# A change to a kernel

A Trainium2 kernel in Tile for eight cores. Each change is traced through the code before it is run; then its result is given, and at the end why.

## The inputs

From the reference program:

~~~python
kernel_name = 'mk_prb_d1_jaxref_r8_58dbd1'
~~~

The reference program's inputs, by name, type and shape, before any split over the cores:

~~~text
L0_attn_x: bfloat16 [16, 512, 128]
L0_attn_ln_g: bfloat16 [128]
L0_attn_ln_b: bfloat16 [128]
L0_attn_Wq: bfloat16 [128, 128]
L0_attn_bq: bfloat16 [128]
L0_attn_Wk: bfloat16 [128, 128]
L0_attn_bk: bfloat16 [128]
L0_attn_Wv: bfloat16 [128, 128]
L0_attn_bv: bfloat16 [128]
L0_ffn_router_w: bfloat16 [8, 128]
L0_ffn_expert_bias: bfloat16 [8]
L0_ffn_w1: bfloat16 [8, 256, 128]
L0_ffn_w3: bfloat16 [8, 256, 128]
L0_ffn_w2: bfloat16 [8, 128, 256]
L0_ffn_sw1: bfloat16 [2, 256, 128]
L0_ffn_sw3: bfloat16 [2, 256, 128]
L0_ffn_sw2: bfloat16 [2, 128, 256]
~~~

## The kernel

This version passes the check below. Parts that the changes do not touch are left out, as marked.

~~~python
import ml_dtypes
import numpy as np
from concourse import mybir
import concourse.bass as bass
F32 = mybir.dt.float32
BF = mybir.dt.bfloat16
I32 = mybir.dt.int32
U32 = mybir.dt.uint32
AF = mybir.ActivationFunctionType
ALU = mybir.AluOpType
AX = mybir.AxisListType
# ... lines 12 to 17 stand in the diff
    p = np.arange(128)
    ident = np.eye(128)
    blockones = (p[:, None] // 8 == np.arange(16)[None, :]).astype(np.float64)
    sel = np.zeros((128, 64))
# ... lines 22 to 28 stand in the diff
    place = np.zeros((128, 4, 128))
    spare = np.zeros((128, 4))
    for i in h:
        place[i, i % 4, spare_row[i]] = 1.0
# ... lines 33 to 39 stand in the diff
    out = outs[0]
    x = ins["L0_attn_x"]
# ... lines 42 to 80 stand in the diff
        bv = sb.tile([128, 128], BF, name="bv")
        nc.gpsimd.dma_start(
            out=bv[:], in_=ins["L0_attn_bv"][:].rearrange("(o p) -> o p", o=1).to_broadcast([128, 128])
        )
        rw_n = sb.tile([8, 128], BF, name="rw_n")
        nc.gpsimd.dma_start(out=rw_n[:], in_=ins["L0_ffn_router_w"][:, :])
# ... lines 87 to 90 left out
        epsc = sb.tile([128, 1], F32, name="epsc")
        nc.vector.memset(epsc[:, 0:1], EPS)
        onesb = sb.tile([128, 128], BF, name="onesb")
        nc.vector.memset(onesb[:], 1.0)
        kg = sb.tile([128, 4, 2, 512], BF, name="kg")
        vp = sb.tile([128, 2, 4, 16, 32], BF, name="vp")
        def clear_v(b, eng):
            eng.memset(vp[:, b].rearrange("p k h c -> p (k h c)").bitcast(F32), 0.0)
            eng.memset(vp[:, b, :, :, 8:9], 1.0)
        clear_v(0, nc.vector)
        warm = sb.tile([128, 2], F32, name="warm")
        nc.scalar.activation(warm[:, 0:1], epsc[:, 0:1], AF.Sqrt)
        bc = lambda ap, sh: ap.to_broadcast(sh)
        mv = sb.tile([128, 2, 4, 2], F32, name="mv")
        rs = sb.tile([128, 2, 2, 4], F32, name="rs")
        xn = sb.tile([128, 2, 4, 128], BF, name="xn")
        xb = sb.tile([128, 2, 4, 128], BF, name="xb")
        xnT = sb.tile([128, 2, 512], BF, name="xnT")
        xaT = sb.tile([128, 2, 512], BF, name="xaT")
        sts = sb.tile([128, 2, 4, 6], F32, name="sts")
        def stat(b, j):
            nc.vector.bn_stats(sts[:, b, j], x_sb[:, b, j])
        def aggr(b, j):
            nc.vector.bn_aggr(mv[:, b, j], sts[:, b, j])
        ve = sb.tile([128, 2, 2, 4], F32, name="ve")
        mhalf = sb.tile([128, 8], F32, name="mhalf")
        nc.vector.memset(mhalf[:], -0.5)
        def var_eps(b, kind):
            if kind:
                nc.vector.tensor_scalar(ve[:, b, 1], mv[:, b, :, 1], 1.0 + EPS, EPS * EPS, ALU.mult, ALU.add)
            else:
                nc.vector.tensor_scalar(ve[:, b, 0], mv[:, b, :, 1], EPS, None, ALU.add)
        def rstd_pow(out_, in_):
            nc.gpsimd.tensor_tensor(out_, in_, mhalf[:, 0 : in_.shape[1]], ALU.pow)
        nmr = sb.tile([128, 2, 4], F32, name="nmr")
        def norm_rows(b, kind, js=range(4)):
# ... lines 127 to 133 stand in the diff
                else:
                    nc.gpsimd.tensor_scalar(
                        dst[:, b, j], x_sb[:, b, j], rstd, nmr[:, kind, j : j + 1], ALU.mult, ALU.add
# ... lines 137 to 182 stand in the diff
        kc = sb.tile([128, 2, 512], BF, name="kc")
        nkb = sb.tile([128, 2], F32, name="nkb")
# ... lines 185 to 199 stand in the diff
            nc.vector.tensor_scalar(
# ... lines 201 to 206 stand in the diff
                if (b, g) == (0, 0):
                    nc.vector.tensor_scalar(
                        kg[:, g, b], kT[:, b], nkb[:, b : b + 1], kmask[:, g : g + 1], ALU.add, ALU.mult
                    )
                else:
                    nc.gpsimd.tensor_scalar(kg[:, g, b], kc[:, b], kmask[:, g : g + 1], 0.0, ALU.mult, ALU.add)
        def v_part(b, tag):
            pv = psB.tile([128, 4, 128], F32, name="pv", tag=tag)
            for kt in range(4):
                nc.tensor.matmul(
                    pv[:, kt], lhsT=xaT[:, b, kt * 128 : kt * 128 + 128], rhs=wqkv[:, 2], start=True, stop=True
                )
            ps["v", b] = pv
        def v_evac(b):
            nc.vector.tensor_tensor(
                vp[:, b, :, :, 0:8],
                ps["v", b][:].rearrange("p k (h d) -> p k h d", d=8),
                bc(bv[:].rearrange("p (h d) -> p h d", d=8).unsqueeze(1), [128, 4, 16, 8]),
                ALU.add,
# ... lines 226 to 232 stand in the diff
        def router_mm(tag):
            rwT = rt["rwT"]
            lp = rt["lp"] = psB.tile([128, 9, 8], F32, name="lp", tag=tag)
            for t in range(8):
                lhs = xrT[:, t // 4].rearrange("d (p j) -> d j p", j=4)[:, t % 4]
                nc.tensor.matmul(lp[:, t], lhsT=lhs, rhs=rwT[:], start=True, stop=True)
            nc.tensor.matmul(lp[:, 8], lhsT=onesb[:], rhs=rwT[:], start=True, stop=True)
        def router_steps():
            lp = rt["lp"]
            S = [128, 8, 8]
# ... lines 243 to 246 left out
            t1 = sb.tile(S, F32, name="t1")
# ... lines 248 to 265 left out
            yield
            df = rt["df"] = sb.tile([128, 8], F32, name="df")
            nc.vector.tensor_tensor(df[:], mx[:, :, 0], mx[:, :, 1], ALU.subtract)
            for t in range(8):
                nc.vector.max_index(ix[:, t], mx[:, t], lg[:, t])
            yield
# ... lines 272 to 311 stand in the diff
        def squares(b):
            nc.gpsimd.tensor_tensor(sq[:, 0, b], qT[:, b], qT[:, b], ALU.mult)
            nc.gpsimd.tensor_tensor(sq[:, 1, b], kc[:, b], kc[:, b], ALU.mult)
        def bound_mm(tag):
            np_ = psB.tile([128, 8, 2, 16], F32, name="np", tag=tag)
            for t in range(8):
                for i in range(2):
                    nc.tensor.matmul(
                        np_[:, t, i],
                        lhsT=sq[:, i, t // 4, (t % 4) * 128 : (t % 4) * 128 + 128],
# ... lines 322 to 326 left out
        def bound_a():
            bd["nm"] = sb.tile([128, 32], F32, name="nm")
            nc.vector.tensor_reduce(bd["nm"][:], bd["np"][:].rearrange("p t i h -> p (i h) t"), op=ALU.max, axis=AX.X)
        def bound_b(tag):
            tp = psB.tile([32, 128], F32, name="nmT", tag=tag)
            nc.tensor.transpose(tp[:], bd["nm"][:], identf)
            bd["cm"] = sb.tile([32, 1], F32, name="cm32")
            nc.vector.tensor_reduce(bd["cm"][:], tp[:], op=ALU.max, axis=AX.X)
        def bound_c(tag):
            rp = psB.tile([1, 32], F32, name="rowp", tag=tag)
            nc.tensor.matmul(rp[:], lhsT=bd["cm"][:], rhs=identf[0:32, 0:32], start=True, stop=True)
            row = sb.tile([1, 32], F32, name="row")
            nc.vector.tensor_copy(row[:], rp[:])
            nc.vector.tensor_tensor(row[:, 0:16], row[:, 0:16], row[:, 16:32], ALU.mult)
            bm = sb.tile([1, 1], F32, name="bm")
            nc.vector.tensor_reduce(bm[:], row[:, 0:16], op=ALU.max, axis=AX.X)
            nc.vector.tensor_scalar(flag[:], bm[:], SAFE_BOUND * SAFE_BOUND, None, ALU.is_le)
        def true_max():
# ... lines 345 to 360 left out
            for b in range(2):
                cp = psB.tile([16, 4, 128], BF, name="cmp", tag="m0")
# ... lines 363 to 365 left out
            for g in range(4):
                nc.vector.tensor_scalar(kg[:, g], kg[:, g], spare[:, g : g + 1], None, ALU.add)
                for b in range(2):
                    pl = psB.tile([128, 512], F32, name="pl", tag="m1")
                    nc.tensor.matmul(
                        pl[:],
                        lhsT=place[0:16, g],
                        rhs=cmt[:, b].rearrange("h q t -> h (q t)"),
                        start=True,
                        stop=True,
                    )
                    qd = qT[:, b] if g == 0 else qx[:, g - 1, b]
                    nc.vector.scalar_tensor_tensor(qd, qd, kept[:, g : g + 1], pl[:], ALU.mult, ALU.add)
        outt = sb.tile([128, 2, 4, 4, 4, 8], BF, name="outt")
        yall = sb.tile([128, 2, 4, 4, 4, 8], F32, name="yall")
        ptiles, avt = {}, {}
        groups = [(b, qh, g) for b in range(2) for qh in range(2) for g in range(4)]
# ... lines 383 to 426 stand in the diff
                avt[G] = psB.tile([128, 512], F32, name="av", tag="m0")
            av = avt[G]
            if G >= 12:
                g = halves(G, kp)[1]
                for kt in range(4):
                    for jp in jps:
                        for i in range(2):
                            j = 2 * jp + i
                            nc.tensor.matmul(
# ... lines 436 to 440 left out
                                skip_group_check=True,
                            )
                return
            for k2 in range(2):
                kt = 2 * kp + k2
# ... lines 446 to 457 left out
        def av_evac(G, cols=slice(0, 256)):
            avss[G] = wk.tile([128, 256], BF, name="avs")
            nc.vector.tensor_copy(avss[G][:, cols], avt[G][:, cols])
        def finish_half(G, tag, kps=(0, 1)):
# ... lines 462 to 464 left out
            ypb = psB.tile([128, 512], F32, name="yp", tag=tag)
# ... lines 466 to 495 left out
        def finish(G, tag="m1"):
# ... lines 497 to 501 left out
            ypb = psB.tile([128, 512], F32, name="yp", tag=tag)
# ... lines 503 to 517 left out
        def last_add(qp, g0, g1):
            r = slice(64 * qp, 64 * qp + 64)
            merge = lambda ap: ap[r, 1, 2:4].rearrange("p q j g d -> p (q j) (g d)")[:, :, 8 * g0 : 8 * g1]
            nc.vector.tensor_tensor(
                merge(outt),
                merge(yall),
                base[r, 1, 2:4].rearrange("p q (j e) -> p (q j) e", j=4)[:, :, 8 * g0 : 8 * g1],
                ALU.add,
            )
        every = sb.tile([128, 4, 8, 256], BF, name="every")
        def send(c, r=slice(0, 128)):
# ... lines 529 to 540 left out
            with tc.collective(replica_groups=[list(range(8))], shared_outs=[got], sems=1, stream=name) as cc:
                (recv,) = cc.sems
                inc = cc.remote_dma_broadcast_einops(got, src, remote_sem=recv, repeat="R p f -> S p R f")
# ... lines 544 to 548 left out
        def send_last():
# ... lines 550 to 552 left out
            with tc.collective(replica_groups=[list(range(8))], shared_outs=got, sems=2, stream="last") as cc:
                incs = [
                    cc.remote_dma_broadcast_einops(g, s, remote_sem=sem, repeat="R p f -> S p R f")
# ... lines 556 to 563 left out
        A, B = "m0", "m1"
        with tc.manual_schedule(engines={E.PE, E.Activation, E.DVE, E.Pool, E.SP}):
            def keep_warm(n, pool, tag):
                wm = pool.tile([128, 512], F32, name="wm", tag=tag)
                for i in range(n):
                    nc.tensor.matmul(
                        wm[:].rearrange("p (a c) -> p a c", a=4),
                        lhsT=onesb[:],
                        rhs=onesb[:].unsqueeze(1).to_broadcast([128, 4, 128]),
                        start=True,
# ... lines 574 to 736 stand in the diff
            weighted_direct(yp2, 0, 1)
            finish_half(14, A)
            yp3 = psS.tile([128, 512], F32, name="yp3", tag="S")
            weighted_direct(yp3, 1, 0)
            weighted_direct(yp3, 1, 1)
            normalize(yp2, last, 2, 1, between=lambda: last_add(1, 0, 2))
            normalize(yp3, last, 3, 1, between=lambda: last_add(1, 2, 3))
            last_add(1, 3, 4)
            send_last()
~~~

## The check

Each version is built for the chip and then run in the instruction-level simulator with its race detector on. The run must end, and the outputs must be finite and agree with the reference within bounds. A version can fail by a data race, a semaphore race, a deadlock, NaN or inf, wrong values, a read of memory that it has not written, or a refusal by the build. The simulator fills memory that was never written with NaN and refuses most reads of bytes that still belong to an earlier tile. Tile gives a tile its slot at its first write; tiles of one tag take their slots in the order in which the code first writes them, while other ready work may be reordered; a deadlock over slots is found when the kernel is built.

## Change 1, to the kernel above

~~~diff
--- before.py
+++ after.py
@@ -12,6 +12,7 @@
 EPS = 1e-5
 SHIFT = 60.0
 SAFE_BOUND = 132.0
+NT = 23
 def input_shard_spec():
     return {"L0_attn_x": (("core_a", "core_b", "hbm"), None, None)}
 def _consts():
@@ -22,7 +23,9 @@
     for j in range(4):
         for c in range(9):
             sel[32 * j + c, 16 * j + c] = 1.0
-    bfc = np.concatenate([ident, blockones, sel], axis=1).astype(ml_dtypes.bfloat16)
+    before = (p[:, None] < p[None, :]).astype(np.float64)
+    row = np.tile(p[None, :].astype(np.float64), (128, 1))
+    bfc = np.concatenate([ident, blockones, sel, before, row], axis=1).astype(ml_dtypes.bfloat16)
     mk = (p[:, None] % 32 // 8 == np.arange(4)[None, :]).astype(np.float32)
     h = np.arange(16)
     spare_row = 32 * (h // 4) + 8 * ((h % 4 + 1) % 4)
@@ -33,7 +36,12 @@
         spare[spare_row[i], i % 4] = 1.0
     bfc = np.concatenate([bfc, place.reshape(128, 512).astype(ml_dtypes.bfloat16)], axis=1)
     iota = np.tile(np.arange(8, dtype=np.float32)[None, :], (128, 1))
-    fc = np.concatenate([mk, iota, np.eye(128), spare, 1.0 - spare], axis=1).astype(np.float32)
+    e = np.arange(8)
+    before8 = np.tile((e[None, :] < e[:, None]).astype(np.float32).reshape(1, 64), (128, 1))
+    iota24 = np.tile(np.arange(24, dtype=np.float32)[None, :], (128, 1))
+    fc = np.concatenate(
+        [mk, iota, np.eye(128), spare, 1.0 - spare, before8, p[:, None], iota24], axis=1
+    ).astype(np.float32)
     return bfc, fc
 def kernel(tc, ins, outs):
     nc = tc.nc
@@ -42,39 +50,47 @@
     bfc_np, fc_np = _consts()
     bfc_d = nc.inline_tensor(bfc_np, name="bf_consts")
     fc_d = nc.inline_tensor(fc_np, name="f_consts")
-    cw_d = nc.dram_tensor("cw_dram", [8, 1024], BF)
+    xn_d = nc.dram_tensor("xn_dram", [1024, 128], BF)
+    y_d = nc.dram_tensor("y_dram", [128 * NT, 128], F32)
     with tc.sbuf_pool(name="sb", bufs=1) as sb, tc.sbuf_pool(name="work", bufs=2) as wk, tc.sbuf_pool(
-        name="pp", bufs=9
+        name="pp", bufs=20
     ) as pp, tc.psum_pool(name="psS", bufs=3) as psS, tc.psum_pool(name="psB", bufs=1) as psB:
         x_sb = sb.tile([128, 2, 4, 128], BF, name="x_sb")
         for b in range(2):
             nc.sync.dma_start(out=x_sb[:, b], in_=x[b].rearrange("(p j) d -> p j d", p=128))
-        bfc = sb.tile([128, 720], BF, name="bfc")
+        bfc = sb.tile([128, 976], BF, name="bfc")
         nc.scalar.dma_start(out=bfc[:, 0:208], in_=bfc_d[:, 0:208])
-        fc = sb.tile([128, 148], F32, name="fc")
+        fc = sb.tile([128, 237], F32, name="fc")
         ident, blk, sel = bfc[:, 0:128], bfc[:, 128:144], bfc[:, 144:208]
-        place = bfc[:, 208:720].rearrange("p (g m) -> p g m", g=4)
+        before, row128 = bfc[:, 208:336], bfc[:, 336:464]
+        before8, pcol, iota24 = fc[:, 148:212], fc[:, 212:213], fc[:, 213:237]
+        place = bfc[:, 464:976].rearrange("p (g m) -> p g m", g=4)
         spare, kept = fc[:, 140:144], fc[:, 144:148]
         kmask, iota8, identf = fc[:, 0:4], fc[:, 4:12], fc[:, 12:140]
-        w1T = sb.tile([128, 20, 128], BF, name="w1T")
-        w3T = sb.tile([128, 20, 128], BF, name="w3T")
-        w2T = sb.tile([128, 2, 10, 128], BF, name="w2T")
+        w1s = sb.tile([128, 4, 128], BF, name="w1s")
+        w3s = sb.tile([128, 4, 128], BF, name="w3s")
+        w2s = sb.tile([128, 2, 2, 128], BF, name="w2s")
+        wcat = sb.tile([128, 3, 16, 128], BF, name="wcat")
+        w2r = sb.tile([128, 2, 8, 128], BF, name="w2r")
+        wt = sb.tile([128, NT, 3, 2, 128], BF, name="wt")
         xrT = sb.tile([128, 2, 512], BF, name="xrT")
         wqkv = sb.tile([128, 3, 128], BF, name="wqkv")
         def tload(dst, src):
             nc.sync.dma_start(out=dst, in_=src, transpose=True)
-        tload(w1T[:, 16:20].rearrange("p t h -> p (t h)"), ins["L0_ffn_sw1"].rearrange("e h d -> (e h) d"))
-        tload(xrT[:].rearrange("p b t -> p (b t)"), x.rearrange("b t d -> (b t) d"))
-        tload(w1T[:, 0:8].rearrange("p t h -> p (t h)"), ins["L0_ffn_w1"][0:4].rearrange("e h d -> (e h) d"))
+        tload(w1s[:].rearrange("p t h -> p (t h)"), ins["L0_ffn_sw1"].rearrange("e h d -> (e h) d"))
         for i, n in enumerate(("L0_attn_Wq", "L0_attn_Wk", "L0_attn_Wv")):
             nc.sync.dma_start(out=wqkv[:, i], in_=ins[n][:, :])
+        tload(xrT[:].rearrange("p b t -> p (b t)"), x.rearrange("b t d -> (b t) d"))
         nc.sync.dma_start(out=fc[:], in_=fc_d[:, :])
-        tload(w1T[:, 8:16].rearrange("p t h -> p (t h)"), ins["L0_ffn_w1"][4:8].rearrange("e h d -> (e h) d"))
-        tload(w3T[:, 16:20].rearrange("p t h -> p (t h)"), ins["L0_ffn_sw3"].rearrange("e h d -> (e h) d"))
-        tload(w3T[:, 0:16].rearrange("p t h -> p (t h)"), ins["L0_ffn_w3"].rearrange("e h d -> (e h) d"))
-        tload(w2T[:, :, 8:10].rearrange("p a e d -> p a (e d)"), ins["L0_ffn_sw2"].rearrange("e d h -> (e d) h"))
-        tload(w2T[:, :, 0:8].rearrange("p a e d -> p a (e d)"), ins["L0_ffn_w2"].rearrange("e d h -> (e d) h"))
-        nc.sync.dma_start(out=bfc[:, 208:720], in_=bfc_d[:, 208:720])
+        nc.sync.dma_start(out=bfc[:, 208:464], in_=bfc_d[:, 208:464])
+        def late_loads():
+            tload(wcat[:, 0].rearrange("p t h -> p (t h)"), ins["L0_ffn_w1"].rearrange("e h d -> (e h) d"))
+            tload(wcat[:, 1].rearrange("p t h -> p (t h)"), ins["L0_ffn_w3"].rearrange("e h d -> (e h) d"))
+            tload(w2r[:].rearrange("p a e d -> p a (e d)"), ins["L0_ffn_w2"].rearrange("e d h -> (e d) h"))
+            nc.sync.dma_start(out=wcat[:, 2].rearrange("p (e a) d -> p a e d", a=2), in_=w2r[:])
+            tload(w3s[:].rearrange("p t h -> p (t h)"), ins["L0_ffn_sw3"].rearrange("e h d -> (e h) d"))
+            tload(w2s[:].rearrange("p a e d -> p a (e d)"), ins["L0_ffn_sw2"].rearrange("e d h -> (e d) h"))
+            nc.sync.dma_start(out=bfc[:, 464:976], in_=bfc_d[:, 464:976])
         vecs = sb.tile([128, 3], BF, name="vecs")
         for i, n in enumerate(("L0_attn_ln_g", "L0_attn_ln_b", "L0_attn_bq")):
             nc.gpsimd.dma_start(out=vecs[:, i : i + 1], in_=ins[n][:].rearrange("(p o) -> p o", o=1))
@@ -127,7 +143,7 @@
             dst = (xn, xb)[kind]
             for j in js:
                 rstd = rs[:, b, kind, j : j + 1]
-                if b == 0 or (kind == 1 and j < 2):
+                if b == 0:
                     nc.vector.tensor_scalar(
                         dst[:, b, j], x_sb[:, b, j], mv[:, b, j, 0:1], rstd, ALU.subtract, ALU.mult
                     )
@@ -137,46 +153,140 @@
                     )
         tps = {}
         def norm_t(b, kind, tag):
-            tp = tps[b, kind] = psB.tile([128, 512], BF, name="tp", tag=tag)
+            tp = tps[b, kind] = bank(tag, BF, "tp")
             for j in range(4):
                 nc.tensor.transpose(tp[:, j * 128 : j * 128 + 128], (xn, xb)[kind][:, b, j], ident)
         def norm_evac(b, kind):
             if kind == 0:
-                nc.vector.tensor_copy(xnT[:, b], tps[b, 0][:])
+                if b == 0:
+                    nc.scalar.activation(xnT[:, b], tps[b, 0][:], AF.Copy)
+                else:
+                    nc.vector.tensor_copy(xnT[:, b], tps[b, 0][:])
             else:
                 nc.vector.tensor_scalar(xaT[:, b], tps[b, 1][:], vecs[:, 0:1], vecs[:, 1:2], ALU.mult, ALU.add)
-        gg = sb.tile([128, 2, 20, 512], BF, name="gg")
-        order = [16, 17, 18, 19] + list(range(16))
-        xcw = sb.tile([128, 8, 2, 512], BF, name="xcw")
-        def ffn_h1(s):
-            b, pair = s // 10, s % 10
+        def bank(tag, dtype=F32, name="bk"):
+            return (psS if tag == "S" else psB).tile([128, 512], dtype, name=name, tag=tag)
+        ggs = sb.tile([128, 2, 4, 512], BF, name="ggs")
+        def gate(dst, hp, w):
+            th = wk.tile([128, 2, 512], F32, name="th")
+            nc.scalar.activation(th[:, :, 0:w], hp[:, :, 0:w], AF.Tanh, scale=0.5)
+            nc.vector.scalar_tensor_tensor(dst, th[:, :, 0:w], 1.0, hp[:, :, 0:w], ALU.add, ALU.mult)
+        def shared_h1(b, pair):
             hp = psS.tile([128, 2, 512], F32, name="hp", tag="S")
-            u = order[2 * pair]
+            u = 2 * pair
             for i in range(2):
-                nc.tensor.matmul(hp[:, i], lhsT=w1T[:, u + i], rhs=xnT[:, b], start=True, stop=True)
-            nc.scalar.activation(gg[:, b, u : u + 2], hp[:], AF.Silu)
-        def ffn_h3(b, k, tag="h3"):
-            u = order[k]
-            h3 = psB.tile([128, 512], F32, name="h3", tag=tag)
-            rhs = xnT[:, b] if u >= 16 else xcw[:, u // 2, b]
-            nc.tensor.matmul(h3[:], lhsT=w3T[:, u], rhs=rhs, start=True, stop=True)
-            nc.vector.tensor_tensor(gg[:, b, u], h3[:], gg[:, b, u], ALU.mult)
+                nc.tensor.matmul(hp[:, i], lhsT=w1s[:, u + i], rhs=xnT[:, b], start=True, stop=True)
+            if b == 0:
+                nc.scalar.activation(ggs[:, b, u : u + 2], hp[:], AF.Silu)
+            else:
+                gate(ggs[:, b, u : u + 2], hp, 512)
+        def shared_h3(b, u, tag):
+            h3 = bank(tag, name="h3")
+            nc.tensor.matmul(h3[:], lhsT=w3s[:, u], rhs=xnT[:, b], start=True, stop=True)
+            nc.vector.tensor_tensor(ggs[:, b, u], h3[:], ggs[:, b, u], ALU.mult)
         base = sb.tile([128, 2, 4, 128], F32, name="base")
-        def ffn_w2(b, qt, k0, k1, st={}):
-            if k0 == 0:
-                st["f"] = psB.tile([128, 512], F32, name="fp", tag="m1")
-            fp = st["f"]
-            for k in range(k0, k1):
-                u = order[k]
+        def shared_w2(b, tag, qts=range(4)):
+            fp = bank(tag, name="fp")
+            for qt in qts:
+                for u in range(4):
+                    nc.tensor.matmul(
+                        fp[:, qt * 128 : qt * 128 + 128],
+                        lhsT=ggs[:, b, u, qt * 128 : qt * 128 + 128],
+                        rhs=w2s[:, u % 2, u // 2],
+                        start=(u == 0),
+                        stop=(u == 3),
+                    )
+            bv_ = base[:, b].rearrange("p q d -> p (q d)")
+            xv = x_sb[:, b].rearrange("p q d -> p (q d)")
+            if b == 0:
+                nc.vector.tensor_tensor(bv_, fp[:], xv, ALU.add)
+            else:
+                nc.vector.scalar_tensor_tensor(bv_, fp[:], 0.5, xv, ALU.mult, ALU.add)
+        idx = sb.tile([128, 24], U32, name="idx")
+        s_u = sb.tile([128, 2, 8], U32, name="s_u")
+        wch = sb.tile([128, 2, 8], F32, name="wch")
+        ek = sb.tile([1, 24], I32, name="ek")
+        xg = sb.tile([128, 24, 128], BF, name="xg")
+        xgT = sb.tile([128, 6, 4, 128], BF, name="xgT")
+        yg = sb.tile([128, 8, 2, 128], F32, name="yg")
+        ggr = {}
+        def tiles(g):
+            return range(4 * g, min(4 * g + 4, NT))
+        def dispatch(g):
+            for k in tiles(g):
+                nc.gpsimd.indirect_dma_start(
+                    out=xg[:, k],
+                    out_offset=None,
+                    in_=xn_d[:, :],
+                    in_offset=bass.IndirectOffsetOnAxis(ap=idx[:, k : k + 1], axis=0),
+                )
+        def fetch(g):
+            for k in tiles(g):
+                v = nc.values_load(
+                    ek[0:1, k : k + 1],
+                    engines=[mybir.EngineType.SP],
+                    min_val=0,
+                    max_val=14,
+                    skip_runtime_bounds_check_because="clamped to 7 and doubled when computed",
+                )
+                nc.sync.dma_start(out=wt[:, k], in_=wcat[:, :, bass.ds(v, 2)])
+        def turn(g):
+            n = len(tiles(g))
+            nc.sync.dma_start(
+                out=xgT[:, g, 0:n], in_=xg[:, 4 * g : 4 * g + n].rearrange("p a d -> p (a d)"), transpose=True
+            )
+        def routed_h1(g):
+            hp = psS.tile([128, 2, 512], F32, name="hp", tag="S")
+            w = 128 * len(tiles(g))
+            for h in range(2):
+                for i, k in enumerate(tiles(g)):
+                    nc.tensor.matmul(
+                        hp[:, h, 128 * i : 128 * i + 128],
+                        lhsT=wt[:, k, 0, h],
+                        rhs=xgT[:, g, i],
+                        start=True,
+                        stop=True,
+                    )
+            ggr[g] = wk.tile([128, 2, 512], BF, name="ggr")
+            gate(ggr[g][:, :, 0:w], hp, w)
+        def routed_h3(g, h, tag):
+            h3 = bank(tag, name="h3")
+            w = 128 * len(tiles(g))
+            for i, k in enumerate(tiles(g)):
                 nc.tensor.matmul(
-                    fp[:, 0:128],
-                    lhsT=gg[:, b, u, qt * 128 : qt * 128 + 128],
-                    rhs=w2T[:, u % 2, u // 2],
-                    start=(k == 0),
-                    stop=(k == 19),
-                )
-            if k1 == 20:
-                nc.vector.tensor_tensor(base[:, b, qt], fp[:, 0:128], x_sb[:, b, qt], ALU.add)
+                    h3[:, 128 * i : 128 * i + 128], lhsT=wt[:, k, 1, h], rhs=xgT[:, g, i], start=True, stop=True
+                )
+            nc.vector.tensor_tensor(ggr[g][:, h, 0:w], h3[:, 0:w], ggr[g][:, h, 0:w], ALU.mult)
+        def routed_w2(g, tag):
+            yp = bank(tag, name="y")
+            n = len(tiles(g))
+            for i, k in enumerate(tiles(g)):
+                for h in range(2):
+                    nc.tensor.matmul(
+                        yp[:, 128 * i : 128 * i + 128],
+                        lhsT=ggr[g][:, h, 128 * i : 128 * i + 128],
+                        rhs=wt[:, k, 2, h],
+                        start=(h == 0),
+                        stop=(h == 1),
+                    )
+            ysb = wk.tile([128, 512], F32, name="ysb")
+            nc.vector.tensor_copy(ysb[:, 0 : 128 * n], yp[:, 0 : 128 * n])
+            nc.sync.dma_start(
+                out=y_d[512 * g : 512 * g + 128 * n, :].rearrange("(a p) d -> p a d", p=128),
+                in_=ysb[:, 0 : 128 * n].rearrange("p (a d) -> p a d", d=128),
+            )
+        def collect(t):
+            for c in range(2):
+                nc.gpsimd.indirect_dma_start(
+                    out=yg[:, t, c],
+                    out_offset=None,
+                    in_=y_d[:, :],
+                    in_offset=bass.IndirectOffsetOnAxis(ap=s_u[:, c, t : t + 1], axis=0),
+                )
+        def combine(t):
+            for c in range(2):
+                bt = base[:, t // 4, t % 4]
+                nc.vector.scalar_tensor_tensor(bt, yg[:, t, c], wch[:, c, t : t + 1], bt, ALU.mult, ALU.add)
         qT = sb.tile([128, 2, 512], BF, name="qT")
         qx = sb.tile([128, 3, 2, 512], BF, name="qx")
         kT = sb.tile([128, 2, 512], BF, name="kT")
@@ -185,15 +295,19 @@
         def QG(g, b, cols, r):
             return qT[r, b, cols] if g == 0 else qx[r, g - 1, b, cols]
         ps = {}
+        bqs = sb.tile([128, 1], F32, name="bqs")
         def q_part(b, tag):
-            pq = psB.tile([128, 512], F32, name="pq", tag=tag)
+            pq = bank(tag, name="pq")
             nc.tensor.matmul(pq[:], lhsT=wqkv[:, 0], rhs=xaT[:, b], start=True, stop=True)
             ps["q", b] = pq
         def q_evac(b):
-            nc.vector.tensor_scalar(qT[:, b], ps["q", b][:], vecs[:, 2:3], 8.0**-0.5, ALU.add, ALU.mult)
+            if b == 0:
+                nc.scalar.activation(qT[:, b], ps["q", b][:], AF.Identity, bias=bqs[:], scale=8.0**-0.5)
+            else:
+                nc.vector.tensor_scalar(qT[:, b], ps["q", b][:], vecs[:, 2:3], 8.0**-0.5, ALU.add, ALU.mult)
             nc.sync.dma_start(out=qx[:, :, b], in_=qT[:, b].unsqueeze(1).to_broadcast([128, 3, 512]))
         def k_part(b, tag):
-            pk = psB.tile([128, 512], F32, name="pk", tag=tag)
+            pk = bank(tag, name="pk")
             nc.tensor.matmul(pk[:], lhsT=wqkv[:, 1], rhs=xaT[:, b], start=True, stop=True)
             ps["k", b] = pk
         def k_evac(b):
@@ -201,6 +315,7 @@
                 kT[:, b], ps["k", b][:], 1.0, 0.0, ALU.mult, ALU.add, accum_out=nkb[:, b : b + 1]
             )
             nc.vector.tensor_scalar(nkb[:, b : b + 1], nkb[:, b : b + 1], -1.0 / 512, None, ALU.mult)
+        def k_centre(b):
             nc.gpsimd.tensor_scalar(kc[:, b], kT[:, b], 1.0, nkb[:, b : b + 1], ALU.mult, ALU.add)
         def k_mask(b, gs):
             for g in gs:
@@ -226,7 +341,7 @@
             )
         rt = {}
         def router_a(tag):
-            rp = psB.tile([128, 512], BF, name="rp", tag=tag)
+            rp = bank(tag, BF, "rp")
             nc.tensor.transpose(rp[:, 0:8], rw_n[:], ident[0:8, 0:8])
             rt["rwT"] = sb.tile([128, 8], BF, name="rwT")
             nc.vector.tensor_copy(rt["rwT"][:], rp[:, 0:8])
@@ -272,40 +387,102 @@
             ixf = sb.tile([128, 8, 2], F32, name="ixf")
             nc.vector.tensor_copy(ixf[:], ix[:, :, 0:2])
             yield
-            w12 = sb.tile([128, 2, 8], F32, name="w12")
-            cw = sb.tile(S, F32, name="cw")
-            cwb = rt["cwb"] = sb.tile([128, 8, 8], BF, name="cwb")
+            oh = sb.tile([128, 2, 8, 8], F32, name="oh")
             iota = iota8.unsqueeze(1)
-            nc.vector.tensor_tensor(cw[:], bc(iota, S), bc(ixf[:, :, 0:1], S), ALU.is_equal)
-            nc.vector.tensor_tensor(t1[:], bc(iota, S), bc(ixf[:, :, 1:2], S), ALU.is_equal)
-            yield
-            th = rt["th"]
-            nc.vector.tensor_scalar(w12[:, 0], th[:], 0.5, 0.5, ALU.mult, ALU.add)
-            nc.vector.tensor_scalar(w12[:, 1], th[:], -0.5, 0.5, ALU.mult, ALU.add)
-            yield
-            nc.vector.tensor_tensor(cw[:], cw[:], bc(w12[:, 0].unsqueeze(2), S), ALU.mult)
-            nc.vector.tensor_tensor(t1[:], t1[:], bc(w12[:, 1].unsqueeze(2), S), ALU.mult)
-            yield
-            nc.vector.tensor_tensor(cwb[:].rearrange("p e t -> p t e"), cw[:], t1[:], ALU.add)
+            nc.vector.tensor_tensor(oh[:, 0], bc(iota, S), bc(ixf[:, :, 0:1], S), ALU.is_equal)
+            nc.vector.tensor_tensor(oh[:, 1], bc(iota, S), bc(ixf[:, :, 1:2], S), ALU.is_equal)
+            m = sb.tile([128, 64], BF, name="m")
+            flat = lambda ap: ap.rearrange("p t e -> p (t e)")
+            nc.vector.tensor_tensor(m[:], flat(oh[:, 0]), flat(oh[:, 1]), ALU.add)
+            yield
+            rk = bank(rt["tag"], name="rk")
+            nc.tensor.matmul(rk[:, 64:72], lhsT=onesb[:], rhs=m[:, 0:8], start=True, stop=False, skip_group_check=True)
+            for t in range(1, 8):
+                nc.tensor.matmul(
+                    rk[:, 64:72], lhsT=onesb[:], rhs=m[:, 8 * t : 8 * t + 8], start=False, stop=(t == 7),
+                    skip_group_check=True,
+                )
+            nc.tensor.matmul(rk[:, 0:64], lhsT=before, rhs=m[:], start=True, stop=False, skip_group_check=True)
+            for t in range(1, 8):
+                nc.tensor.matmul(
+                    rk[:, 8 * t : 64], lhsT=onesb[:], rhs=m[:, 0 : 64 - 8 * t], start=False, stop=(t == 7),
+                    skip_group_check=True,
+                )
+            nq = sb.tile([128, 8], F32, name="nq")
+            nc.vector.tensor_scalar(nq[:], rk[:, 64:72], 1.0 / 128, None, ALU.mult)
+            yield
+            c88 = sb.tile(S, F32, name="c88")
+            nc.vector.tensor_tensor(c88[:], bc(iota8.unsqueeze(1), S), bc(nq[:].unsqueeze(2), S), ALU.is_lt)
+            te = sb.tile([128, 8], F32, name="te")
+            nc.vector.tensor_reduce(te[:], c88[:], op=ALU.add, axis=AX.X)
+            yield
+            b88 = before8.rearrange("p (e f) -> p e f", e=8)
+            nc.vector.tensor_tensor(c88[:], b88, bc(te[:].unsqueeze(1), S), ALU.mult)
+            tb = sb.tile([128, 8], F32, name="tb")
+            nc.vector.tensor_reduce(tb[:], c88[:], op=ALU.add, axis=AX.X)
+            yield
+            sl = sb.tile(S, F32, name="sl")
+            rk3 = rk[:, 0:64].rearrange("p (t e) -> p t e", e=8)
+            nc.vector.scalar_tensor_tensor(sl[:], bc(tb[:].unsqueeze(1), S), 128.0, rk3, ALU.mult, ALU.add)
+            nc.vector.tensor_tensor(
+                oh[:].rearrange("p c t e -> p c (t e)"),
+                oh[:].rearrange("p c t e -> p c (t e)"),
+                bc(flat(sl[:]).unsqueeze(1), [128, 2, 64]),
+                ALU.mult,
+            )
+            sf = sb.tile([128, 16], F32, name="sf")
+            nc.vector.tensor_reduce(sf[:], oh[:].rearrange("p c t e -> p (c t) e"), op=ALU.add, axis=AX.X)
+            yield
+            su = s_u[:].rearrange("p c t -> p (c t)")
+            nc.vector.tensor_copy(su, sf[:])
+            au = sb.tile([128, 16], U32, name="au")
+            nc.vector.tensor_scalar(au[:], su, 7, None, ALU.logical_shift_right)
+            af = sb.tile([128, 16], F32, name="af")
+            nc.vector.tensor_copy(af[:], au[:])
+            bf = sb.tile([128, 16], F32, name="bf")
+            nc.vector.scalar_tensor_tensor(bf[:], af[:], -128.0, sf[:], ALU.mult, ALU.add)
+            yield
+            oa = sb.tile([128, 2, 8, 24], BF, name="oa")
+            A = [128, 16, 24]
+            oa3 = oa[:].rearrange("p c t a -> p (c t) a")
+            nc.vector.tensor_tensor(oa3, bc(iota24.unsqueeze(1), A), bc(af[:].unsqueeze(2), A), ALU.is_equal)
+            pa = sb.tile([128, 16, 2, 24], BF, name="pa")
+            nc.vector.tensor_scalar(pa[:, :, 0], oa3, pcol, None, ALU.mult)
+            for c in range(2):
+                nc.vector.tensor_tensor(
+                    pa[:, 8 * c : 8 * c + 8, 1], oa[:, c], bc(iota8.unsqueeze(2), [128, 8, 24]), ALU.mult
+                )
+            yield
+            ik = bank(rt["tag"], name="ik")
+            ob = sb.tile([128, 16, 128], BF, name="ob")
+            for i in range(16):
+                nc.vector.tensor_scalar(ob[:, i], row128, bf[:, i : i + 1], None, ALU.is_equal)
+                nc.tensor.matmul(
+                    ik[:, 0:48],
+                    lhsT=ob[:, i],
+                    rhs=pa[:, i].rearrange("p h a -> p (h a)"),
+                    start=(i == 0),
+                    stop=(i == 15),
+                )
+            ee = sb.tile([1, 8], F32, name="ee")
+            nc.vector.tensor_tensor(ee[:], tb[0:1], te[0:1], ALU.add)
+            ce = sb.tile([1, 24, 8], F32, name="ce")
+            E8 = [1, 24, 8]
+            nc.vector.tensor_tensor(ce[:], bc(ee[:].unsqueeze(1), E8), bc(iota24[0:1].unsqueeze(2), E8), ALU.is_le)
+            ef = sb.tile([1, 24], F32, name="ef")
+            nc.vector.tensor_reduce(ef[:], ce[:], op=ALU.add, axis=AX.X)
+            nc.vector.tensor_scalar(ek[:], ef[:], 7.0, 2.0, ALU.min, ALU.mult)
+            ih = sb.tile([128, 24], F32, name="ih")
+            nc.vector.tensor_scalar(ih[:], ik[:, 24:48], 128.0, None, ALU.mult)
+            nc.vector.tensor_tensor(idx[:], ih[:], ik[:, 0:24], ALU.add)
             yield
         def router_th():
             th = rt["th"] = sb.tile([128, 8], F32, name="th")
             nc.scalar.activation(th[:], rt["df"][:], AF.Tanh, scale=0.5)
-        def router_cp(tag):
-            cp = rt["cp"] = psB.tile([64, 128], BF, name="cp", tag=tag)
-            nc.tensor.transpose(cp[:], rt["cwb"][:].rearrange("p e t -> p (e t)"), ident)
-        def router_bcast():
-            cs = sb.tile([64, 128], BF, name="cs")
-            nc.vector.tensor_copy(cs[:], rt["cp"][:])
-            nc.sync.dma_start(out=cw_d[:, :].rearrange("e (t p) -> (e t) p", t=8), in_=cs[:])
-            cwB = sb.tile([128, 2, 8, 512], BF, name="cwB")
-            for b in range(2):
-                nc.sync.dma_start(
-                    out=cwB[:, b], in_=cw_d[:, 512 * b : 512 * b + 512].unsqueeze(0).to_broadcast([128, 8, 512])
-                )
-            for b in range(2):
-                for e in range(8):
-                    nc.gpsimd.tensor_tensor(xcw[:, e, b], xnT[:, b], cwB[:, b, e], ALU.mult)
+        def router_weights():
+            th = rt["th"]
+            nc.vector.tensor_scalar(wch[:, 0], th[:], 0.25, 0.25, ALU.mult, ALU.add)
+            nc.vector.tensor_scalar(wch[:, 1], th[:], -0.25, 0.25, ALU.mult, ALU.add)
         flag = sb.tile([1, 1], I32, name="flag")
         sq = sb.tile([128, 2, 2, 512], BF, name="sq")
         bd = {}
@@ -383,44 +560,49 @@
         def halves(G, kp):
             i = G - 12
             return i // 2, 2 * (i % 2) + kp
-        def scores_half(G, kp):
+        def scores_half(G, kp, split):
             qp, g = halves(G, kp)
             ss = [psS.tile([128, 2, 4, 2, 64], F32, name="s", tag="S") for _ in range(2)]
-            for kt in range(4):
-                for j in range(4):
-                    r = slice(32 * j, 32 * j + 32)
-                    nc.tensor.matmul(
-                        ss[j // 2][:, j % 2, kt],
-                        lhsT=kg[r, g, 1, kt * 128 : kt * 128 + 128],
-                        rhs=QG(g, 1, slice(256, 512), r).rearrange("r (q p) -> r q p", q=2)[
-                            :, :, 64 * qp : 64 * qp + 64
-                        ],
-                        start=True,
-                        stop=True,
-                    )
-            for jp in range(2):
-                p = ptiles[G, kp, jp] = pp.tile([128, 2, 4, 128], BF, name="p")
-                nc.scalar.activation(p[:], ss[jp][:].rearrange("k j t q p -> k j t (q p)"), AF.Exp, bias=-SHIFT)
-        def scores(G, kp):
+            for jps in ((1,), (0,)) if split else ((0, 1),):
+                for kt in range(4):
+                    for jp in jps:
+                        for j in (2 * jp, 2 * jp + 1):
+                            r = slice(32 * j, 32 * j + 32)
+                            nc.tensor.matmul(
+                                ss[j // 2][:, j % 2, kt],
+                                lhsT=kg[r, g, 1, kt * 128 : kt * 128 + 128],
+                                rhs=QG(g, 1, slice(256, 512), r).rearrange("r (q p) -> r q p", q=2)[
+                                    :, :, 64 * qp : 64 * qp + 64
+                                ],
+                                start=True,
+                                stop=True,
+                            )
+                for jp in jps:
+                    p = ptiles[G, kp, jp] = pp.tile([128, 2, 4, 128], BF, name="p")
+                    nc.scalar.activation(p[:], ss[jp][:].rearrange("k j t q p -> k j t (q p)"), AF.Exp, bias=-SHIFT)
+        def scores(G, kp, split=False, redo=False):
             b, qh, g = groups[G]
             if G >= 12:
-                scores_half(G, kp)
+                scores_half(G, kp, split)
                 return
             ss = [psS.tile([128, 2, 2, 256], F32, name="s", tag="S") for _ in range(2)]
-            for k2 in range(2):
-                kt = 2 * kp + k2
-                for j in range(4):
-                    r = slice(32 * j, 32 * j + 32)
-                    nc.tensor.matmul(
-                        ss[j // 2][:, j % 2, k2],
-                        lhsT=kg[r, g, b, kt * 128 : kt * 128 + 128],
-                        rhs=QG(g, b, slice(qh * 256, qh * 256 + 256), r),
-                        start=True,
-                        stop=True,
-                    )
-            for jp in range(2):
-                p = ptiles[G, kp, jp] = pp.tile([128, 2, 2, 256], BF, name="p")
-                nc.scalar.activation(p[:], ss[jp][:], AF.Exp, bias=-SHIFT)
+            for jps in ((1,), (0,)) if split else ((0, 1),):
+                for k2 in range(2):
+                    kt = 2 * kp + k2
+                    for jp in jps:
+                        for j in (2 * jp, 2 * jp + 1):
+                            r = slice(32 * j, 32 * j + 32)
+                            nc.tensor.matmul(
+                                ss[j // 2][:, j % 2, k2],
+                                lhsT=kg[r, g, b, kt * 128 : kt * 128 + 128],
+                                rhs=QG(g, b, slice(qh * 256, qh * 256 + 256), r),
+                                start=True,
+                                stop=True,
+                            )
+                for jp in jps:
+                    if not redo:
+                        ptiles[G, kp, jp] = pp.tile([128, 2, 2, 256], BF, name="p")
+                    nc.scalar.activation(ptiles[G, kp, jp][:], ss[jp][:], AF.Exp, bias=-SHIFT)
         def weighted(G, kp, jps=(0, 1)):
             b, qh, g = groups[G]
             if kp == 0 and 0 in jps:
@@ -574,163 +756,181 @@
                         stop=True,
                     )
             keep_warm(10, psS, "S")
+            late_loads()
             stat(0, 0)
             for j in range(1, 4):
                 stat(0, j)
                 aggr(0, j - 1)
             aggr(0, 3)
-            nc.scalar.activation(rs[:, 0, 0], mv[:, 0, :, 1], AF.Sqrt, bias=epsc[:])
+            var_eps(0, 0)
+            var_eps(0, 1)
+            merged = lambda t, b: t[:, b].rearrange("p k j -> p (k j)")
+            nc.scalar.activation(merged(rs, 0), merged(ve, 0), AF.Sqrt)
             nc.scalar.activation(warm[:, 1:2], warm[:, 0:1], AF.Silu)
-            var_eps(0, 1)
-            rstd_pow(rs[:, 0, 1], ve[:, 0, 1])
             stat(1, 0)
-            nc.vector.reciprocal(rs[:, 0, 0], rs[:, 0, 0])
+            nc.vector.reciprocal(merged(rs, 0), merged(rs, 0))
+            norm_rows(0, 1)
+            norm_t(0, 1, A)
             norm_rows(0, 0)
-            norm_t(0, 0, A)
-            aggr(1, 0)
+            norm_t(0, 0, B)
+            norm_evac(0, 1)
             norm_evac(0, 0)
+            nc.vector.tensor_scalar(bqs[:], vecs[:, 2:3], 8.0**-0.5, None, ALU.mult)
+            nc.sync.dma_start(out=xn_d[0:512, :].rearrange("(j p) d -> p j d", p=128), in_=xn[:, 0])
+            k_part(0, A)
+            q_part(0, "S")
+            q_evac(0)
+            k_evac(0)
+            k_mask(0, (0,))
+            k_centre(0)
+            shared_h1(0, 0)
+            shared_h1(0, 1)
+            k_mask(0, (1,))
             stat(1, 1)
             stat(1, 2)
+            aggr(1, 0)
+            stat(1, 3)
             aggr(1, 1)
-            stat(1, 3)
             aggr(1, 2)
-            norm_rows(0, 1, (0,))
             aggr(1, 3)
-            norm_rows(0, 1, (1,))
             var_eps(1, 0)
             var_eps(1, 1)
-            merged = lambda t: t[:, 1].rearrange("p k j -> p (k j)")
-            rstd_pow(merged(rs), merged(ve))
-            norm_rows(0, 1, (2, 3))
-            ffn_h1(0)
-            ffn_h1(1)
+            rstd_pow(merged(rs, 1), merged(ve, 1))
             router_a(B)
-            ffn_h1(2)
-            norm_t(0, 1, A)
-            norm_evac(0, 1)
             router_mm(B)
+            rt["tag"] = A
+            scores(0, 0)
+            scores(0, 1)
             R = router_steps()
             step = lambda: next(R)
             step()
-            ffn_h1(3)
-            q_part(0, A)
+            step()
             nc.vector.scalar_tensor_tensor(
                 nmr[:], rs[:, 1], -1.0, bc(mv[:, 1, :, 0].unsqueeze(1), [128, 2, 4]), ALU.mult, ALU.mult
             )
-            q_evac(0)
+            norm_rows(1, 0)
+            nc.sync.dma_start(out=xn_d[512:1024, :].rearrange("(j p) d -> p j d", p=128), in_=xn[:, 1])
             norm_rows(1, 1)
-            norm_rows(1, 0)
-            clear_v(1, nc.gpsimd)
-            step()
-            ffn_h1(4)
-            k_part(0, B)
-            k_evac(0)
+            k_mask(0, (2, 3))
             squares(0)
-            k_mask(0, (0,))
-            step()
-            norm_t(1, 1, A)
+            for _ in range(100):
+                try:
+                    step()
+                except StopIteration:
+                    break
+            scores(1, 0)
+            router_th()
+            router_weights()
+            fetch(0)
+            dispatch(0)
+            norm_t(1, 1, B)
             norm_evac(1, 1)
-            ffn_h1(5)
-            ffn_h1(6)
+            k_part(1, A)
+            k_evac(1)
+            k_centre(1)
             q_part(1, B)
             q_evac(1)
-            step()
-            ffn_h1(7)
-            k_part(1, A)
-            k_evac(1)
             squares(1)
-            step()
-            ffn_h1(8)
+            scores(1, 1)
+            v_part(0, A)
+            v_evac(0)
+            bound_mm(B)
+            bound_a()
+            bound_b(A)
+            bound_c(B)
+            dispatch(1)
+            scores(2, 0)
+            scores(2, 1)
+            clear_v(1, nc.gpsimd)
+            v_part(1, A)
+            v_evac(1)
             norm_t(1, 0, B)
             norm_evac(1, 0)
-            k_mask(0, (1, 2, 3))
-            k_mask(1, range(4))
-            step()
-            ffn_h1(9)
-            v_part(0, A)
-            step()
-            v_evac(0)
-            step()
-            ffn_h1(10)
-            router_th()
-            v_part(1, B)
-            step()
-            v_evac(1)
-            step()
-            step()
-            step()
-            ffn_h1(11)
-            ffn_h1(12)
-            ffn_h1(13)
-            router_cp(A)
-            router_bcast()
-            ffn_h1(14)
-            bound_mm(A)
-            bound_a()
-            ffn_h3(0, 0, B)
-            ffn_h1(15)
-            bound_b(A)
-            ffn_h1(16)
-            ffn_h3(0, 1, B)
-            bound_c(A)
-            ffn_h1(17)
-            ffn_h3(0, 2, B)
-            ffn_h1(18)
-            ffn_h1(19)
-            keep_warm(4, psB, A)
-            nc.scalar.activation(warm[:, 1:2], warm[:, 0:1], AF.Exp)
             v = nc.values_load(flag[0:1, 0:1], min_val=0, max_val=1)
             with tc.If(v == 0):
                 true_max()
-            h3s = [(b, k) for b in range(2) for k in range(4, 20)]
-            fs = [(b, qt) for b in range(2) for qt in range(4)]
-            nh = nf = 0
-            def h3(tag):
-                nonlocal nh
-                if nh < 32:
-                    ffn_h3(*h3s[nh], tag)
-                    nh += 1
-            for G in range(16):
-                f = nf < 8 and nh >= 16 * (fs[nf][0] + 1)
-                scores(G, 0)
-                if f:
-                    if G < 15:
-                        ffn_w2(*fs[nf], 0, 13)
-                        finish(G - 2, A)
-                    else:
-                        finish(G - 2, A)
-                        ffn_w2(*fs[nf], 0, 20)
-                        last_add(0, 0, 4)
-                        send(3, slice(0, 64))
+                for G in range(3):
+                    for kp in range(2):
+                        scores(G, kp, redo=True)
+            def av(G):
+                weighted(G, 0)
+                weighted(G, 1)
+                av_evac(G)
+            late = False
+            for G in range(3, 16):
+                g = G - 5
+                scores(G, 0, split=late)
+                late = False
+                if G == 3:
+                    fetch(1)
+                    turn(0)
+                    av(0)
+                    finish(0)
+                    shared_h3(0, 0, B)
+                    shared_h3(0, 1, A)
+                elif G == 4:
+                    k_mask(1, range(4))
+                    turn(1)
+                    fetch(2)
+                    finish(1)
+                    av(2)
+                    shared_h3(0, 2, B)
+                    shared_h3(0, 3, A)
+                    finish(2)
                 else:
-                    if G > 1:
-                        finish(G - 2)
-                    if G:
-                        h3(A)
-                        h3(B)
-                    else:
-                        ffn_h3(0, 3, B)
-                        ffn_h3(1, 0, A)
-                        ffn_h3(1, 1, B)
+                    finish(G - 2)
+                if 0 < g < 7:
+                    routed_w2(g - 1, A)
+                if 0 <= g < 6:
+                    if g + 2 < 6:
+                        turn(g + 2)
+                    if g + 3 < 6:
+                        fetch(g + 3)
+                    routed_h1(g)
+                    late = True
+                if G in (11, 12):
+                    shared_h1(1, G - 11)
+                    late = True
+                if G == 13:
+                    shared_w2(1, A)
+                if G == 15:
+                    for t in (6, 7):
+                        combine(t)
+                    last_add(0, 0, 4)
+                    send(3, slice(0, 64))
                 scores(G, 1)
-                if G:
-                    weighted(G - 1, 0)
-                    weighted(G - 1, 1)
-                    av_evac(G - 1)
+                if G == 3:
+                    av(1)
+                    dispatch(2)
+                elif G == 4:
+                    av(3)
+                    shared_w2(0, B)
+                    dispatch(3)
+                    dispatch(4)
+                    dispatch(5)
                 else:
-                    ffn_h3(1, 2, A)
-                    ffn_h3(1, 3, B)
-                if G < 15:
-                    if f:
-                        ffn_w2(*fs[nf], 13, 20)
-                        nf += 1
-                        h3(A)
-                    elif G:
-                        h3(B)
-                        h3(A)
-                for c, ready in ((0, 8), (1, 9), (2, 13)):
-                    if G == ready:
-                        send(c)
+                    av(G - 1)
+                if 0 <= g < 6:
+                    routed_h3(g, 0, B)
+                    routed_h3(g, 1, A)
+                if G == 11:
+                    for t in range(8):
+                        collect(t)
+                if G in (11, 12):
+                    shared_h3(1, 2 * (G - 11), B)
+                    shared_h3(1, 2 * (G - 11) + 1, A)
+                if G == 12:
+                    combine(0)
+                    combine(1)
+                    send(0)
+                if G == 13:
+                    combine(2)
+                    combine(3)
+                    send(1)
+                if G == 14:
+                    combine(4)
+                    combine(5)
+                    send(2)
             last = slice(64, 128)
             yp2 = psB.tile([128, 512], F32, name="yp2", tag=B)
             weighted_direct(yp2, 0, 0)
~~~

### Trace

1. Hunks in order.
- Constants: `NT = 23`; `before`, `row`, `before8`, `pcol`, `iota24` are added; `bfc` grows to 976 columns and `fc` to 237.
- Memory: DRAM `xn_d` and `y_d` replace `cw_d`; pool `pp` goes from 9 to 20 bufs; `w1T`, `w3T`, `w2T` are replaced by `w1s`, `w3s`, `w2s`, `wcat`, `w2r`, `wt`.
- Norm and evacuation: some work moves to ScalarE; `bank()` takes tags S, m0, m1.
- FFN: `gg` and `xcw` go; `ggs`, `xg`, `xgT`, `yg`, `idx`, `s_u`, `wch`, `ek`, and work tiles `th`, `ggr`, `ysb` arrive, with dispatch, fetch, turn, collect and combine.
- Router: slot numbers by matmul (`rk`, `ik`) replace the broadcast weights and `cwB`.
- Scores: `split` and `redo`. Schedule: rewritten.

2. Constant columns. `bfc` is 128+16+64+128+128+512 = 976, so `place` at 464:976 is right. `fc` is 4+8+128+4+4+64+1+24 = 237; `before8` 148:212, `pcol` 212:213 and `iota24` 213:237 agree. The loads cover 0:208, 208:464 and 464:976. Closed.

3. Does the ranking give unique slots? With lhsT `before` (p<q), `rk[:, 0:64]` counts earlier partitions. For t=1 the ones matmul adds `m[:, 0:56]` into columns 8:64; for t=7 it adds `m[:, 0:8]` into 56:64. Each column block therefore gains all earlier tiles. The totals in 64:72 finish before the second `start=True`. The Trainium skill's PSUM page says that flag clears bits over the bank and leaves the data, so the totals survive. Closed.

4. Is 23 tiles enough? There are 2048 assignments over 8 experts, each rounded up to 128: at most 16+7 = 23. `te` counts iota values below n/128, which is the ceiling (at most 8). `before8` holds f<e, so `tb` is the exclusive prefix. Slots are at most 2943, inside `y_d`. Closed.

5. Inverse index: `ik` receives sum of `ob`[p,i,q]·`pa`[p,i,·], giving p in columns 0:24 and t in 24:48; `idx` = 128t+p. `xn_d` is written "(j p) d" per batch, row 512b+128j+p, matching t=4b+j in `router_mm`. Unused slots give 0, a valid row. The bf16 values 0..127 are exact. Closed.

6. Weight selection: `ek` is min(count,7)·2, so `bass.ds(v, 2)` stays within 16. `wcat[:, 0]` holds two 128-row tiles per expert, and `wcat[:, 2]` is arranged (e a), so index 2e+h is right. All three are written in `late_loads` before `fetch(0)`. Closed.

7. Scale of the gate: (tanh(x/2)+1)·x is twice silu. Batch 1 shared output takes 0.5 in `shared_w2`; routed output takes `wch` = 0.25±0.25·tanh, half the sigmoid. Batch 0 uses Silu with no factor. The gate reads one PSUM input, `hp`, and `th` is SBUF, so the one-PSUM-input rule holds. `bqs` is written before `q_evac(0)`, and the activation gives 8^-0.5·(q+bq). Closed.

8. Order of routed groups. Trip G=5, g=0: `turn(2)`, `fetch(3)`, `routed_h1(0)`, then h3(0). G=10, g=5: three tiles (20..22), w=384. G=11: `routed_w2(5)` stores the last rows, then `collect(t)`. `dispatch(2)` at G=3 and 3..5 at G=4 precede their turns in the code. Combine 0,1 follows `shared_w2(0, B)` at G=4; combine 4,5 at G=14 follows `shared_w2(1, A)` at G=13. Closed.

9. Probability tiles: six pairs (G 0..2) are held before G=3, 12 tiles. `scores(3, 0)` makes 14; `av(0)` frees 4; peak stays under 20. `redo` rewrites `ptiles` under the `If` with the corrected `kg` and `qT`, before any read by `av`. Closed.

10. PSUM: S is 3 slots of [128,2,512] F32 at two banks each, 6 banks; m0 and m1 add 2; total 8. `rk` in m0 is last read for `sl`, and `ik` follows in m0. The `av`, h3 and y tiles alternate with evacuations in code order. Closed.

11. Does SBUF still hold everything? The growth is large: `pp` gains 11·2048 = 22528 and `wt` alone is 23·3·2·128·2 = 35328. Bytes per partition of visible tiles after the change:
- `x_sb` 2048, `bfc` 1952, `fc` 948, `w1s`+`w3s`+`w2s` 3072: 8020.
- `wcat` 12288, `w2r` 4096, `wt` 35328: running 59732.
- `xrT` 2048, `wqkv` 768, `bv` 256, `onesb` 256: 63060.
- `kg` 8192, `vp` 8192: 79444.
- `xn`, `xb`, `xnT`, `xaT` 2048 each: 87636.
- `ggs` 8192, `base` 4096: 99924.
- `xg` 6144, `xgT` 6144, `yg` 8192: 120404.
- `qT` 2048, `qx` 6144, `kT` 2048, `kc` 2048: 132692.
- `outt` 2048, `yall` 4096, `every` 16384: 155220.
- `sq` 4096, `ob` 4096, `oa` 768, `pa` 1536, `oh` 512: 166228.
- `pp` 20·2048 = 40960: 207188.
- `work` at 2 bufs: `th` 8192, `ggr` 4096, `ysb` 4096, `avs` 1024: 224596.
Small router and statistics tiles and the left-out lines can only add to this.

12. What is the limit? The Trainium skill's SBUF page gives 224 KiB active and about 208 KiB usable once the 16 KiB descriptor scratch is taken: 212992 bytes. The visible sum passes that by 11604 bytes. Could tiles share space? The `sb` tiles have different names in a pool of bufs=1, and without `offset=`, which this kernel does not use, only tiles of one tag share slots, so `wcat`, `w2r`, `every` and the rest each keep their own; all three pools are open together in one `with`. Could the scratch be absent? The kernel still issues gpsimd DMAs, including the indirect ones, which use it.

13. Cross-check with the old version under the same counting. The removed tiles are `gg` 40960, `xcw` 16384, `cwB` 16384, and `w1T`, `w3T`, `w2T` 15360: 89088. The additions listed, `pp` included, come to about 129 KB. The old total is therefore about 186 KB, which fits, so the method does not contradict the passing kernel. The new total does not fit.

14. Weighing: routing arithmetic, index ranges, PSUM slots and the order of DRAM round trips close. The one finding is the space total, over the usable partition size by at least 11 KB on visible tiles; it is met when pools are allocated, before any run. The remaining uncertainty is how much scratch this build reserves: against the full 229376 bytes the visible sum would fit with under 5 KB left. The forecast is a refusal by the build for lack of SBUF space.

Verdict before the run: the build refuses it (chance of passing: 23 in 100).

### Result

The version was refused by the build.

~~~text
ValueError: Not enough space for pool "pp" with 40 kb per partition, max_allocated=0 in MemoryType.SB. There was 20.65625 kb per partition left
Pool allocated at kernel.py:72
~~~

## Trying a fix

Steps 11 and 12 found it: `pp` asks for 40 kb (20 x 2048 bytes) where 20.65625 kb are left, so 19.34375 kb must go. Cutting `pp` to 15 slots gives 10 kb; holding `wt` as 16 reused slots, not 23, gives 10.5 kb.

~~~diff
--- before.py
+++ after.py
@@ -54,5 +54,5 @@
     y_d = nc.dram_tensor("y_dram", [128 * NT, 128], F32)
     with tc.sbuf_pool(name="sb", bufs=1) as sb, tc.sbuf_pool(name="work", bufs=2) as wk, tc.sbuf_pool(
-        name="pp", bufs=20
+        name="pp", bufs=15
     ) as pp, tc.psum_pool(name="psS", bufs=3) as psS, tc.psum_pool(name="psB", bufs=1) as psB:
         x_sb = sb.tile([128, 2, 4, 128], BF, name="x_sb")
@@ -73,5 +73,5 @@
         wcat = sb.tile([128, 3, 16, 128], BF, name="wcat")
         w2r = sb.tile([128, 2, 8, 128], BF, name="w2r")
-        wt = sb.tile([128, NT, 3, 2, 128], BF, name="wt")
+        wt = sb.tile([128, 16, 3, 2, 128], BF, name="wt")
         xrT = sb.tile([128, 2, 512], BF, name="xrT")
         wqkv = sb.tile([128, 3, 128], BF, name="wqkv")
@@ -230,5 +230,5 @@
                     skip_runtime_bounds_check_because="clamped to 7 and doubled when computed",
                 )
-                nc.sync.dma_start(out=wt[:, k], in_=wcat[:, :, bass.ds(v, 2)])
+                nc.sync.dma_start(out=wt[:, k % 16], in_=wcat[:, :, bass.ds(v, 2)])
         def turn(g):
             n = len(tiles(g))
@@ -243,5 +243,5 @@
                     nc.tensor.matmul(
                         hp[:, h, 128 * i : 128 * i + 128],
-                        lhsT=wt[:, k, 0, h],
+                        lhsT=wt[:, k % 16, 0, h],
                         rhs=xgT[:, g, i],
                         start=True,
@@ -255,5 +255,5 @@
             for i, k in enumerate(tiles(g)):
                 nc.tensor.matmul(
-                    h3[:, 128 * i : 128 * i + 128], lhsT=wt[:, k, 1, h], rhs=xgT[:, g, i], start=True, stop=True
+                    h3[:, 128 * i : 128 * i + 128], lhsT=wt[:, k % 16, 1, h], rhs=xgT[:, g, i], start=True, stop=True
                 )
             nc.vector.tensor_tensor(ggr[g][:, h, 0:w], h3[:, 0:w], ggr[g][:, h, 0:w], ALU.mult)
@@ -266,5 +266,5 @@
                         yp[:, 128 * i : 128 * i + 128],
                         lhsT=ggr[g][:, h, 128 * i : 128 * i + 128],
-                        rhs=wt[:, k, 2, h],
+                        rhs=wt[:, k % 16, 2, h],
                         start=(h == 0),
                         stop=(h == 1),
~~~

`pp` needs 30 kb and 31.15625 kb are left. At most 14 probability tiles live, after `scores(3, 0)`; `av(0)` frees four before `scores(3, 1)`. `fetch(4)` and `fetch(5)` reuse slots after `routed_w2(0)` and `routed_w2(1)`. Hidden faults remain possible: many `values_load` registers, untested indirect DMAs, and `true_max` touching `kg` before `k_mask(1, range(4))` if that branch runs. Chance of passing: 74 in 100.

The patched version was refused by the build.

~~~text
ValueError: Unable to balance aps with more than 3 dims for APs wcat_118 and w2r_119 with shapes [128, 2, 8, 128] and [128, 16, 1, 128]; aps [[6144, 128], [128, 2], [256, 8], [1, 128]] and [[2048, 128], [128, 16], [1, 1], [1, 128]]
Generated at kernel.py:90
ant_traceback:   File "test.py", line 546, in test_kernel
_ret = kernel(tc, ins, outs)
File "kernel.py", line 759, in kernel
late_loads()
File "kernel.py", line 90, in late_loads
nc.sync.dma_start(out=wcat[:, 2].rearrange("p (e a) d -> p a e d", a=2), in_=w2r[:])
I-197:  SP DMACopy wait:S[DMAHW4_88]>=32 wait:S[DMAHW5_88]>=16 out=[sym_ap(wcat_118)] in=[sym_ap(w2r_119)] queue=qSPDynamicHW mode=Copy oob_is_err=True cce_op=AluOpType.bypass single_packet=False ant_dge_precooked=False  update:S[DMAHW5_88]+=16 layer=timed_kernel
~~~

### A second try, on top of the first

The run shows that the first fault is gone: the pools are placed, and a fault that it hid now shows in `late_loads`. The message names the copy from `w2r` to `wcat[:, 2]`, which change 1 added. The view `(e a) d -> p a e d` of `wcat` has steps 6144, 128, 256 and 1 with counts 128, 2, 8 and 128. None of these dims merge, because `a` steps 128 while `e`, inside it, steps 256. That makes four dims, and the build balances at most three. The pattern on `w2r` is contiguous, but it cannot remove a dim of the destination. The repair must keep index 2e+a and drop one dim. Two copies, one for each `a`, leave partition, `e` and `d` on both sides, and together write all 16 blocks before any `fetch`.

~~~diff
--- before.py
+++ after.py
@@ -88,5 +88,6 @@
             tload(wcat[:, 1].rearrange("p t h -> p (t h)"), ins["L0_ffn_w3"].rearrange("e h d -> (e h) d"))
             tload(w2r[:].rearrange("p a e d -> p a (e d)"), ins["L0_ffn_w2"].rearrange("e d h -> (e d) h"))
-            nc.sync.dma_start(out=wcat[:, 2].rearrange("p (e a) d -> p a e d", a=2), in_=w2r[:])
+            for a in range(2):
+                nc.sync.dma_start(out=wcat[:, 2].rearrange("p (e a) d -> p a e d", a=2)[:, a], in_=w2r[:, a])
             tload(w3s[:].rearrange("p t h -> p (t h)"), ins["L0_ffn_sw3"].rearrange("e h d -> (e h) d"))
             tload(w2s[:].rearrange("p a e d -> p a (e d)"), ins["L0_ffn_sw2"].rearrange("e d h -> (e d) h"))
~~~

Each copy now has shape [128, 8, 128] on both sides, so three dims suffice, with disjoint destinations and no added space. The `fetch` source is written with four dims too, but its two 128-element blocks are contiguous and should merge. Further hidden faults may lie in the runtime-offset reads, register use, the indirect DMAs, or the `true_max` branch reading `kg` before its second half is masked. Chance of passing: 66 in 100.

The patched version passed the check.

The run confirms that the pools fit and that the two copies into `wcat[:, 2]` build; the patched version was not run on a chip. Both faults are cured. The patch gives up five `pp` slots and having all 23 weight tiles resident, so `fetch(4)` and `fetch(5)` must wait for earlier groups. The pass does not show that the `If` arm ran. There `true_max` reads all of `kg` and adds `spare` to it while the batch 1 half is still unwritten, and `k_mask(1, range(4))` later overwrites that half without `spare`. The patch leaves this as it is, a place to mend.

## Why change 1 failed

The first message gives its rule: a pool must fit in what the pools before it leave of a partition. Before the change, `bufs=9` and the older tiles kept within that.

The second fault has another rule, also from its message: a DMA is refused when its two patterns cannot be balanced within three dims. Swapping the order of `e` and `a` on one side uses up four. Before the change nothing reordered this weight on chip: `w2T` was loaded by transposing DMAs, and the matmul picked its block with `w2T[:, u % 2, u // 2]`.

On a chip. The build refuses this version, so no program exists and nothing reaches a chip.

The trace in hindsight. The forecast was right, by the right cause. Steps 11 and 12 decided it: the visible sum of 224596 recounts correctly and exceeds 212992 by 11604. That is a lower bound, since the message's own shortfall is 19808 bytes. Step 12 takes the 208 KiB usable size from the SBUF page; left-out lines could only add to the sum.

Step 13's "about 186 KB" is off. The new tiles and slots come to 129280 bytes, and `bfc` and `fc` grow by 868, so the old total is 224596 − 130148 + 89088 = 183536. The conclusion that the old version fits stands.

The first result closes step 14's doubt about the reserved scratch as far as refusal goes. Step 14 also speaks of "the one finding", but there was a second fault. Step 6 checked the index 2e+h of `wcat[:, 2]`, which is right, and did not count the dims of the copy that fills it.

The pass of the patched version agrees with the index arithmetic of steps 3 to 8, without testing each alone. Step 9's peak of 14 is consistent with `bufs=15`; its claim about `redo` is tested only if the `If` arm ran. That claim holds for batch 0, which groups 0 to 2 use; the step misses that `k_mask(1, range(4))` now comes after `true_max`.

To carry over. When a change adds tiles to a pool or raises a pool's `bufs`, add up every SBUF pool that is open together with it, in bytes per partition, against the usable SBUF size, counting each distinct tag and each slot. Then see which tiles could reuse slots whose last reader has finished. For each new DMA that reorders dims, also count the dims left after merging.
